# A change to a kernel

A Trainium2 kernel in raw Bass. Each change is traced through the code before it is run; then its result is given, and at the end why.

## The inputs

From the reference program:

~~~python
kernel_name = 'mk_xattn_ffn_d1_seqx_r2_7e6635'
~~~

The reference program's inputs, by name, type and shape:

~~~text
x: float32 [8, 512, 512]
ctx_1024: float32 [8, 77, 512]
mask_BxS_ff1: float32 [8, 512]
mask_BxS2_ik0: int32 [8, 77]
L0_xattn_Ws: float32 [512, 512]
L0_xattn_W: float32 [512, 512]
L0_xattn_w: float32 [512, 1]
L0_xattn_b: float32 [1, 512]
L0_xattn_Wcw: float32 [1, 512]
L0_xattn_bcw: float32 [1]
L0_xattn_Wcb: float32 [1, 512]
L0_xattn_bcb: float32 [1]
L0_ffn_gate_w: float32 [8, 512]
L0_ffn_gate_b: float32 [8]
L0_ffn_w1: float32 [8, 512, 2048]
L0_ffn_b1: float32 [8, 2048]
L0_ffn_w2: float32 [8, 2048, 512]
L0_ffn_b2: float32 [8, 512]
~~~

## The kernel

This version passes the check below. Parts that the changes do not touch are left out, as marked.

~~~python
import concourse.bass as bass
from concourse import mybir
from contextlib import ExitStack
def xattn_moe_kernel(nc, x, ctx, mask, Ws, W, w, b, Wcw, bcw, Wcb, bcb, gate_w, gate_b, w1, b1, w2, b2, out):
    fp32 = mybir.dt.float32
    i32 = mybir.dt.int32
    u32 = mybir.dt.uint32
    f32r = mybir.dt.float32r
    ALU = mybir.AluOpType
    ACT = mybir.ActivationFunctionType
    X = mybir.AxisListType.X
    ds = bass.ds
    P = 128
    B, S, D = x.shape
    T = ctx.shape[1]
    E, _, FF = w1.shape
    DC = D // P
    NI = S // P
    NF = FF // P
    TOK = B * S
    CAP = -(-5 * TOK // (4 * E))
    NS = CAP // P
    assert NS * P == CAP and NF % 8 == 0 and B % 2 == 0
    G = 4
    HALF = 32
    NG = -(-T // G)
    TP = NG * G
    HB_ = B // 2
    EPS = 1e-5
    NEG = 1e30
    BIG = 1.0e6
    MAGIC = 1597463007.0
    PAY = D + 4
    QF = 2
    NU = NF // QF
    NW = 4
    assert NU % 2 == 0 and NS == NW + 1 and NU >= 4
    buf = nc.dram_tensor("dispatched", (E * CAP, PAY), fp32, kind="Internal").ap()
    out_rows = out.rearrange("b s d -> (b s) d")
    st = ExitStack()
    with st:
        def sb(name, shape, dt=fp32):
            return st.enter_context(nc.sbuf_tensor(name, shape, dt))
        def sem(name):
            return st.enter_context(nc.semaphore(name))
        def phase():
            return st.enter_context(ExitStack())
        def part(stack, name, shape, dt=fp32):
            return stack.enter_context(nc.sbuf_tensor(name, shape, dt))[(slice(None),) * len(shape)]
        b1T = sb("b1T", [P, E * NF])
        tiles_ctl = sb("tiles_ctl", [1, E], i32)
        slot_idx = [sb(f"slot_idx{k}", [P, NI], u32) for k in (0, 1)]
        ident = sb("ident", [P, P])
        triu = sb("triu", [P, P])
        ones = sb("ones", [P, P])
        onesel = sb("onesel", [P, G, G])
        fold = sb("fold", [HALF + G, G])
        wsel = sb("wsel", [P, G, G])
        w_col = sb("w_col", [P, DC])
        b_col = sb("b_col", [P, DC])
        wc_col = sb("wc_col", [P, 2, DC])
        bc_col = sb("bc_col", [P, 2])
        gwT_high = sb("gwT_high", [P, DC, E], f32r)
        gwT_low = sb("gwT_low", [P, DC, E], f32r)
        gb_row = sb("gb_row", [P, E])
        mask_i = sb("mask_i", [T, B], i32)
        maskf = sb("maskf", [T, B])
        active = sb("active", [T, B])
        kpos = sb("kpos", [T, 4, B])
        t_index = sb("t_index", [P, 1])
        col_index = sb("col_index", [P, P])
        group_edge = sb("group_edge", [1, B, NG])
        past_edge = sb("past_edge", [1, B, NG])
        counts = sb("counts", [1, 4, B])
        ctl = sb("ctl", [1, 2, B], i32)
        erev = sb("erev", [P, E])
        ebase = sb("ebase", [P, E])
        tokid = sb("tokid", [P, NI])
        ln_st = sb("ln_st", [P, B, NI, 6])
        ln_mv = sb("ln_mv", [P, B, NI, 2])
        mean_x = sb("mean_x", [P, B, NI])
        var_x = sb("var_x", [P, B, NI])
# ... lines 83 to 100 left out
        onehot = sb("onehot", [P, NI, E])
        top = sb("top", [P, 2, NI])
        psum_e = sb("psum_e", [P, NI])
        run = sb("run", [P, NI + 1, E])
        cume = sb("cume", [P, 2, NI, E])
        pos = sb("pos", [P, 5, NI])
        out_idx = sb("out_idx", [P, NS], u32)
        load_n = sb("load_n", [1, 3, E])
        tile_edge = sb("tile_edge", [1, E, NS - 1])
        past_tile = sb("past_tile", [1, E, NS - 1])
        attention = phase()
        prelude = phase()
        Ws_sb = part(prelude, "Ws_sb", [P, DC, D])
        ctx_sb = part(prelude, "ctx_sb", [T, B, D])
        W_sb = part(prelude, "W_sb", [P, DC, D])
        perm = part(prelude, "perm", [T, B, T])
        wc_wide = part(prelude, "wc_wide", [P, 2, DC, P])
        ctxT = part(prelude, "ctxT", [P, DC, B, T])
        maskw = part(prelude, "maskw", [T, B, P])
        b1rows = part(prelude, "b1rows", [E * NF, P])
        gw_rows = part(prelude, "gw_rows", [E, D])
        blank = part(prelude, "blank", [P, PAY])
        prelude.close()
        h_ring = part(attention, "h_ring", [P, G, DC, S])
        partial = part(attention, "partial", [P, 2, S])
        rho_rows = part(attention, "rho_rows", [HALF + G, S])
        z = part(attention, "z", [P, NI, T])
        pw = part(attention, "pw", [P, 2, NI, T])
        pay = [part(attention, f"pay{k}", [P, NI, PAY]) for k in (0, 1)]
        logit_rows = part(attention, "logit_rows", [E, S])
        W_high = part(attention, "W_high", [P, DC, D], f32r)
        W_low = part(attention, "W_low", [P, DC, D], f32r)
        xn = part(attention, "xn", [P, NI, D])
        xnT_high = part(attention, "xnT_high", [P, DC, S], f32r)
        xnT_low = part(attention, "xnT_low", [P, DC, S], f32r)
        featT = [part(attention, f"featT{k}", [P, DC, S]) for k in (0, 1)]
        txtT = part(attention, "txtT", [P, DC, B, TP])
        bias_row = part(attention, "bias_row", [P, B, T])
        cw_row = part(attention, "cw_row", [P, B, T])
        cb_row = part(attention, "cb_row", [P, B, T])
        x_all = part(attention, "x_all", [P, B, NI, D])
        attention.close()
        experts = phase()
        w1s = [part(experts, f"w1s{k}", [P, DC, QF * P]) for k in (0, 1)]
        w2s = [part(experts, f"w2s{k}", [P, QF, D]) for k in (0, 1)]
        xin = part(experts, "xin", [P, 2, NS, PAY])
        hx = [part(experts, f"hx{k}", [P, D]) for k in (0, 1)]
        y_out = part(experts, "y_out", [P, NS, D])
        b2wide = part(experts, "b2wide", [P, 2, D])
# ... lines 150 to 158 left out
        PS = st.enter_context(nc.psum_tensor("PS", [P, 8, 512], fp32))
        bankA = [PS[:, q, :] for q in (0, 1, 6, 7)]
        bankP = [PS[:, 2, :], PS[:, 3, :]]
        bankR = [PS[q * HALF:q * HALF + G, 3, :] for q in (0, 1)]
        bankR_all = PS[0:HALF + G, 3, :]
        bankT = PS[:, 4, :]
# ... lines 165 to 169 left out
        s_mask = sem("mask_loaded")
        s_ctx = sem("keys_loaded")
        s_Ws = sem("key_projection_loaded")
        s_ldw = sem("small_weights_loaded")
        s_ldW = sem("W_loaded")
        s_x = [sem(f"x_loaded_{n}") for n in range(B)]
        s_blank = sem("slots_blanked")
        s_pre = sem("prelude_dve_step")
        s_preA = sem("prelude_bank_filled")
        s_preF = sem("prelude_bank_read")
        s_lateF = sem("gates_and_b1_read")
        s_preA2 = sem("attended_keys_counted")
        s_perm = sem("permutations_built")
        s_gw = sem("gate_weights_transposed")
        s_gwr = sem("gate_weights_in_sbuf")
        s_wide = sem("wide_columns_built")
        s_ctl = sem("group_counts_ready")
        s_xn = sem("xn_ready")
        s_xnhigh = sem("xnT_high_parts_ready")
        s_Wsplit = sem("W_split")
        s_clear = sem("psum_cleared")
        s_afull = sem("bankA_filled")
        s_afree = sem("bankA_read")
        s_h = sem("tanh_ready")
        s_sum = sem("partial_ready")
        s_gch = sem("partial_chain")
        s_hfree = sem("rho_key_done")
        s_rfree = sem("bankR_read")
        s_row = sem("rho_group_transposed")
        s_ep = sem("epilogue_chain")
        s_zs = sem("scores_shifted")
        s_exp = sem("exp_done")
        s_wsin = sem("gates_in_ready")
        s_ws = sem("gates_ready")
        s_x2 = sem("x2_ready")
        s_lprod = sem("logit_rows_in_psum")
        s_lrows = sem("logit_rows_ready")
        s_lraw = sem("raw_logits_ready")
        s_lread = sem("bankL_read")
        s_lgd = sem("logits_shifted")
        s_lge = sem("logits_exp_done")
        s_gsum = sem("exp_sums_ready")
        s_affine = sem("scale_and_offset_ready")
        s_lnx = sem("x_statistics_ready")
        s_run = sem("slot_chain")
        s_ready = sem("slots_computed")
        s_oh = sem("onehot_ready")
        s_cnt = sem("expert_counts_ready")
        s_slot = sem("slots_ready")
        s_store = [sem(f"x2_stored_{k}") for k in (0, 1)]
# ... lines 220 to 246 left out
        def z_half(rows, hf):
            return rows[:, hf * HB_:(hf + 1) * HB_, :].rearrange("p b t -> p (b t)")
        WIDE = NW * P
        HP = QF + 1
        FILLS = [s for p in range(NU // 2 - 1) for s in (p, p + 2)]
        assert sorted(set(FILLS)) == list(range(NS))
        PRE_FILLS = B + 2 + 2 * DC
        EPI_STEPS = 31
        RUN_STEPS = 14
        def wait_apart(engine, semaphore, value):
            value = value if isinstance(value, int) else engine.to_reg(value)
            engine.wait_ge(s_const, 1)
            engine.wait_ge(semaphore, value)
# ... lines 260 to 262 left out
            def load_x(n):
                sp.dma_start(x_all[:, n, :, :], x[n].rearrange("(i p) d -> p i d", p=P)).then_inc(s_x[n], 16)
# ... lines 265 to 272 left out
            def load_w1(e, i, k):
                sp.dma_start(w1s[k][:, :, :], w1[ds(e, 1), :, ds(i * QF * P, QF * P)]
                             .rearrange("e (c p) f -> p (e c) f", p=P)).then_inc(s_w1[k], 16)
            def load_w2(e, i, k):
                sp.dma_start(w2s[k][:, :, :], w2[ds(e, 1), ds(i * QF * P, QF * P), :]
                             .rearrange("e (g p) d -> p (e g) d", p=P)).then_inc(s_w2[k], 16)
            def batch(bb, k):
                sp.wait_ge(s_x2, bb + 1)
                sp.dma_start(out[bb].rearrange("(i p) d -> p i d", p=P), pay[k][:, :, 0:D]).then_inc(s_store[k], 16)
# ... lines 282 to 288 left out
            def load_rows(e):
                sp.dma_start(xin[:, ds(e % 2, 1), :, :].rearrange("p k s d -> p (k s) d"),
                             buf[ds(e * CAP, CAP), :].rearrange("(s p) d -> p s d", p=P)).then_inc(s_xin, 16)
                sp.dma_start(b2wide[:, ds(e % 2, 1), :].rearrange("p k d -> p (k d)"),
                             b2[ds(e, 1), :].broadcast_to([P, D])).then_inc(s_b2, 16)
# ... lines 294 to 300 left out
                def ahead(j, i, k, e_to, i_to, rows=False):
                    sp.wait_ge(s_w1l, j + 1)
                    load_w1(e_to, i_to, k)
                    if rows:
                        sp.wait_ge(s_yr, e * NS + 1)
                        load_rows(e + 1)
                    sp.wait_ge(s_w2l, j + 1)
                    load_w2(e_to, i_to, k)
# ... lines 309 to 324 left out
        def _(pool):
            pool.memset(ones[:, :], 1.0).then_inc(s_const, 1)
            pool.memset(ident[:, :], 0.0).then_inc(s_const, 1)
            pool.memset(blank[:, :], 0.0).then_inc(s_const, 1)
            pool.memset(onesel[:, :, :], 0.0).then_inc(s_const, 1)
            pool.memset(fold[:, :], 0.0).then_inc(s_const, 1)
            pool.memset(txtT[:, :, :, T:TP], 0.0).then_inc(s_const, 1)
            pool.memset(run[:, :, :], 0.0).then_inc(s_const, 1)
            pool.iota(col_index[:, :], pattern=[[1, P]], base=0, channel_multiplier=0,
# ... lines 334 to 349 left out
            pool.affine_select(out=triu[:, :], in_=ones[:, :], compare_op=ALU.is_ge, fill=0.0,
                               base=0, pattern=[[1, P]], channel_multiplier=-1).then_inc(s_const, 1)
            pool.affine_select(out=onesel[:, :, :], in_=onesel[:, :, :], compare_op=ALU.not_equal, fill=1.0,
                               base=0, pattern=[[1, G], [-1, G]], channel_multiplier=0).then_inc(s_const, 1)
            pool.affine_select(out=fold[:, :], in_=fold[:, :], compare_op=ALU.not_equal, fill=1.0,
# ... lines 355 to 369 left out
            def batch(bb, k):
                wait_apart(pool, s_lread, bb + 3)
                step = 0
                def link(ins):
                    nonlocal step
                    step += 1
                    ins.then_inc(s_run, 1)
                    wait_apart(pool, s_run, bb * RUN_STEPS + step)
                cnt, tot = counts_in[:, 0, :, :], counts_in[:, 1, :, :]
                link(pool.tensor_copy(run[:, 0, :], run[:, NI, :]))
                for i in range(NI):
                    link(pool.tensor_tensor(run[:, i + 1, :], run[:, i, :], tot[:, i, :], ALU.add))
                link(pool.tensor_tensor(cume[:, 0, :, :], cnt, run[:, 0:NI, :], ALU.add))
                pool.tensor_tensor(cume[:, 1, :, :], onehot[:, :, :],
                                   ebase[:, None, :].broadcast_to([P, NI, E]), ALU.mult)
                link(pool.tensor_tensor(cume[:, 0, :, :], cume[:, 0, :, :], onehot[:, :, :], ALU.mult))
                half = E // 2
                while half:
                    link(pool.tensor_tensor(cume[:, :, :, 0:half], cume[:, :, :, 0:half],
                                            cume[:, :, :, half:2 * half], ALU.add))
                    half //= 2
                before, base = cume[:, 0, :, 0], cume[:, 1, :, 0]
                pool.tensor_scalar(pos[:, 2, :], before, float(CAP), BIG, ALU.is_gt, ALU.mult)
                link(pool.tensor_tensor(pos[:, 0, :], before, base, ALU.add))
                link(pool.tensor_scalar(pos[:, 1, :], pos[:, 0, :], -1.0, None, ALU.add))
                link(pool.tensor_tensor(pos[:, 4, :], pos[:, 1, :], pos[:, 2, :], ALU.add))
                link(pool.tensor_copy(slot_idx[k][:, :], pos[:, 4, :]))
                assert step == RUN_STEPS, step
                pool.sem_inc(s_ready, 1)
                wait_apart(pool, s_x2, bb + 1)
                wait_apart(pool, s_slot, bb + 2)
                for i in range(NI):
                    pool.indirect_dma_start(buf, bass.IndirectOffsetOnAxis(ap=slot_idx[k][:, i:i + 1], axis=0),
                                            pay[k][:, i, :], None, bounds_check=E * CAP - 1,
                                            oob_is_err=False).then_inc(s_scat, 16)
                pool.wait_ge(s_scat, (bb + 1) * NI * 16)
                pool.sem_inc(s_payfree, 1)
# ... lines 407 to 420 left out
        def _(act):
            act.dma_start(gw_rows[:, :], gate_w).then_inc(s_ldw, 16)
            act.dma_start(b1rows[:, :], b1.rearrange("e (f p) -> (e f) p", p=P)).then_inc(s_ldw, 16)
            act.dma_start(w_col[:, :], w.rearrange("(c p) o -> p (c o)", p=P),
                          allow_slow_non_contiguous=True).then_inc(s_ldw, 16)
            act.dma_start(b_col[:, :], b.rearrange("o (c p) -> p (o c)", p=P),
# ... lines 427 to 434 left out
            def x_highs(n):
                for c in range(DC):
                    wait_apart(act, s_afull, n * 2 * DC + c + 1)
                    act.activation(xnT_high[:, c, :], bankA[c], ACT.Copy).then_inc(s_xnhigh, 1)
            def column(tensor, n, i):
                return tensor[:, ds(n, 1), i:i + 1].rearrange("p b i -> p (b i)")
            def normalise(n):
                for i in range(NI):
                    ins = act.activation(xn[:, i, :], x_all[:, ds(n, 1), i, :].rearrange("p b d -> p (b d)"),
                                         ACT.Identity, bias=column(shift_x, n, i),
                                         scale=column(rstd_x.bitcast(fp32), n, i))
                ins.then_inc(s_xn, 1)
            f = 0
            def filled():
                nonlocal f
                f += 1
                act.wait_ge(s_preA, f)
                return bankP[(f - 1) % 2]
# ... lines 453 to 458 left out
                act.activation(z_half(bias_row, hf), bk[:, 0:HB_ * T], ACT.Copy).then_inc(s_preF, 1)
            act.wait_ge(s_ldW, 16)
            act.activation(W_high[:, :, :], W_sb[:, :, :], ACT.Copy).then_inc(s_Wsplit, 1)
            act.wait_ge(s_ldw, 9 * 16)
            for c in range(DC):
                for hf in (0, 1):
                    bk = filled()
                    act.activation(txtT[:, c, hf * HB_:(hf + 1) * HB_, 0:T],
                                   bk[:, 0:HB_ * T].rearrange("p (b t) -> p b t", b=HB_),
                                   ACT.Identity, bias=b_col[:, c:c + 1]).then_inc(s_preF, 1)
            assert f == PRE_FILLS
            act.wait_ge(s_preF, PRE_FILLS)
            x_highs(0)
            act.wait_ge(s_Wsplit, 2)
            x_highs(1)
            act.wait_ge(s_lnx, 4)
            normalise(2)
            act.wait_ge(s_ctl, 1)
            def gate_exp(bb):
                act.wait_ge(s_lgd, bb + 1)
                act.activation(lge[:, :, :], lgd[:, :, :], ACT.Exp).then_inc(s_lge, 1)
            def batch(bb, ib, k, last):
                n = act.value_load(ctl[0:1, 0, ds(bb, 1)], min_val=1, max_val=NG)
                k0 = act.value_load(ctl[0:1, 1, ds(bb, 1)], min_val=0, max_val=B * NG)
                wait_apart(act, s_afree, 2 * DC * (bb + 1))
                with act.Fori(0, n) as g:
                    for t in range(G):
                        wait_apart(act, s_hfree, (k0 + g) * G + t + 1)
                        for c in range(DC):
                            ins = act.activation(h_ring[:, t, c, :], featT[k][:, c, :], ACT.Tanh,
                                                 bias=txtT[:, c, ds(bb, 1), ds(g * G + t, 1)].rearrange("p b t -> p (b t)"))
                        ins.then_inc(s_h, 1)
                if not last:
                    x_highs(bb + 2)
                act.wait_ge(s_zs, bb + 1)
                act.activation(z[:, :, :], z[:, :, :], ACT.Exp).then_inc(s_exp, 1)
                gate_exp(bb)
                if not last:
                    normalise((bb + 3) % B)
                act.wait_ge(s_wsin, bb + 1)
                for m in (0, 1):
                    act.activation(ws[:, m, :], ws_in[:, m, :], ACT.Tanh, bias=bc_col[:, m:m + 1]).then_inc(s_ws, 1)
                act.wait_ge(s_payfree, bb + 1)
                act.wait_ge(s_store[k], ib * 16 + 16)
                wait_apart(act, s_affine, bb + 1)
                for i in range(NI):
                    ins = act.activation(pay[k][:, i, 0:D], x_all[:, ds(bb, 1), i, :].rearrange("p b d -> p (b d)"),
                                         ACT.Identity, bias=affine[:, 1, i:i + 1], scale=affine[:, 0, i:i + 1])
                ins.then_inc(s_x2, 1)
            with act.Fori(0, HB_ - 1) as i:
                for k in (0, 1):
                    batch(2 * i + k, i, k, False)
            for k in (0, 1):
                batch(B - 2 + k, HB_ - 1, k, True)
            gate_exp(B)
            act.wait_ge(s_tiles, 1)
            def w1_high(j, k, n):
                act.wait_ge(s_w1[k], (n + 1) * 16)
                act.wait_ge(s_up, HP * j + HP)
                act.activation(w1h[k][:, :, :], w1s[k][:, :, :], ACT.Copy).then_inc(s_w1h, 1)
            def w2_high(j, k, n):
                act.wait_ge(s_w2[k], (n + 1) * 16)
                act.wait_ge(s_dn, j + 1)
                act.activation(w2h[k][:, :, :], w2s[k][:, :, :], ACT.Copy).then_inc(s_w2h, 1)
            def hidden(j):
                for m in range(HP):
                    act.wait_ge(s_hl, HP * j + m + 1)
                    wait_apart(act, s_up, HP * (j + 2) + m + 1)
                    for f in ([m] if m < QF else range(QF)):
                        if m < QF:
                            src, cols = bankH[f], slice(0, WIDE)
                        else:
                            src, cols = bankH4[:, f * P:(f + 1) * P], slice(WIDE, CAP)
                        ins = act.activation(relu_out[:, f, cols], src, ACT.Relu, bias=b1T[:, ds(j * QF + f, 1)])
                    ins.then_inc(s_hf, 1)
            def x_high(fill, e, s, bank):
                act.wait_ge(s_xf, fill + 1)
                act.activation(xh[:, ds(e % 2, 1), :, ds(s * P, P)].rearrange("p k c n -> p (k c) n"),
                               bankH[bank].rearrange("p (c n) -> p c n", c=DC), ACT.Copy).then_inc(s_xh, 1)
# ... lines 538 to 540 left out
            def first_turn(e):
                w1_high(e * NU + 1, 1, e * (NU // 2))
                hidden(e * NU)
                w2_high(e * NU, 0, e * (NU // 2))
# ... lines 545 to 582 left out
        def _(dve):
            def wait(engine, semaphore, value):
                engine.wait_ge(semaphore, value)
            class Chain:
                def __init__(self, semaphore, base):
                    self.semaphore, self.base, self.n = semaphore, base, 0
                def link(self, ins, apart=False):
                    self.n += 1
                    ins.then_inc(self.semaphore, 1)
                    (wait_apart if apart else wait)(dve, self.semaphore, self.base + self.n)
            dve.sem_inc(s_rfree, 1)
            dve.sem_inc(s_hfree, G)
            dve.sem_inc(s_yr, 1)
            dve.sem_inc(s_ready, 1)
# ... lines 597 to 599 left out
            dve.sem_inc(s_dn, 2)
            pre = Chain(s_pre, 0)
            dve.wait_ge(s_mask, 16)
            dve.wait_ge(s_const, 20)
# ... lines 604 to 609 left out
            pre.link(dve.scalar_tensor_tensor(kpos[:, 0, :], bankT[0:T, B:2 * B], t_index[0:T, 0:1], kpos[:, 3, :],
                                              ALU.add, ALU.subtract))
            pre.link(dve.scalar_tensor_tensor(kpos[:, 1, :], kpos[:, 3, :], -1.0, kpos[:, 0, :],
                                              ALU.add, ALU.subtract))
            pre.link(dve.tensor_tensor(kpos[:, 2, :], kpos[:, 1, :], active[:, :], ALU.mult))
            pre.link(dve.tensor_tensor(kpos[:, 3, :], kpos[:, 2, :], kpos[:, 0, :], ALU.add))
            for n in range(B):
                dve.tensor_scalar(maskw[:, n, :], ones[0:T, :], maskf[:, n:n + 1], None, ALU.mult)
# ... lines 618 to 620 left out
            pre.link(dve.tensor_tensor(past_edge[:, :, :], counts[:, 0, :][:, :, None].broadcast_to([1, B, NG]),
                                       group_edge[:, :, :], ALU.is_gt))
            pre.link(dve.tensor_reduce(counts[:, 1, :], past_edge[:, :, :], X, ALU.add))
            pre.link(dve.tensor_scalar(counts[:, 1, :], counts[:, 1, :], 1.0, None, ALU.max))
            pre.link(dve.tensor_tensor_scan(counts[:, 2, :], ones[0:1, 0:B], counts[:, 1, :], 0.0,
                                            ALU.mult, ALU.add))
            pre.link(dve.tensor_tensor(counts[:, 3, :], counts[:, 2, :], counts[:, 1, :], ALU.subtract))
            pre.link(dve.tensor_copy(ctl[:, 0, :], counts[:, 1, :]))
            pre.link(dve.tensor_copy(ctl[:, 1, :], counts[:, 3, :]))
            dve.nop().then_inc(s_ctl, 1)
            pre.link(dve.memset(bankT, 0.0))
            def rsqrt(chain, y_bits, var, n):
                v, t0, t1 = rsq_v[:, n, :], rsq_t[:, 0, n, :], rsq_t[:, 1, n, :]
                y = y_bits.bitcast(fp32)
                chain.link(dve.tensor_scalar(v, var, EPS, None, ALU.add))
                chain.link(dve.tensor_scalar(y_bits, v.bitcast(i32), -0.5, MAGIC, ALU.mult, ALU.add))
                for _ in range(3):
                    chain.link(dve.tensor_tensor(t0, y, y, ALU.mult))
                    chain.link(dve.scalar_tensor_tensor(t1, t0, -0.5, v, ALU.mult, ALU.mult))
                    chain.link(dve.scalar_tensor_tensor(y, t1, 1.5, y, ALU.add, ALU.mult))
                return y, v
            def moments(chain, batches):
                for n in batches:
                    dve.wait_ge(s_x[n], 16)
                    for i in range(NI):
                        ins = dve.bn_stats(ln_st[:, n, i, :], x_all[:, n, i, :])
                chain.link(ins)
                for n in batches:
                    for i in range(NI):
                        ins = dve.bn_aggr(ln_mv[:, n, i, :], ln_st[:, n, i, :])
                chain.link(ins)
                some = slice(batches[0], batches[-1] + 1)
                dve.tensor_copy(mean_x[:, some, :], ln_mv[:, some, :, 0])
                chain.link(dve.tensor_copy(var_x[:, some, :], ln_mv[:, some, :, 1]))
                y, v = rsqrt(chain, rstd_x[:, some, :], var_x[:, some, :], some)
                dve.scalar_tensor_tensor(shift_x[:, some, :], mean_x[:, some, :], -1.0, y, ALU.mult, ALU.mult)
                chain.link(dve.tensor_tensor(std_x[:, some, :], v, y, ALU.mult))
                dve.sem_inc(s_lnx, 1)
            def one(tensor, n):
                return tensor[:, ds(n, 1), :].rearrange("p b i -> p (b i)")
            def normalise(n):
                for i in range(NI):
                    ins = dve.tensor_scalar(xn[:, i, :], x_all[:, ds(n, 1), i, :].rearrange("p b d -> p (b d)"),
                                            one(mean_x, n)[:, i:i + 1], one(rstd_x.bitcast(fp32), n)[:, i:i + 1],
                                            ALU.subtract, ALU.mult)
                ins.then_inc(s_xn, 1)
            def x_lows(n):
                for c in range(DC):
                    wait_apart(dve, s_xnhigh, n * DC + c + 1)
                    dve.tensor_tensor(xnT_low[:, c, :], bankA[c], xnT_high[:, c, :].bitcast(fp32), ALU.subtract)\
                       .then_inc(s_afree, 1)
            def logit_evac(n):
                wait_apart(dve, s_lprod, n + 1)
                dve.tensor_copy(logit_rows[:, :], bankL[0:E, :]).then_inc(s_lrows, 1)
            def evac_f(n, k, c):
                wait_apart(dve, s_afull, n * 2 * DC + DC + c + 1)
                dve.tensor_copy(featT[k][:, c, :], bankA[c]).then_inc(s_afree, 1)
            def read_raw(n):
                dve.wait_ge(s_lraw, n + 1)
                dve.tensor_copy(lraw[n][:, :, :], rawL).then_inc(s_lread, 1)
            moments(pre, [0])
            normalise(0)
            moments(pre, [1])
            dve.wait_ge(s_Wsplit, 1)
            dve.tensor_tensor(W_low[:, :, :], W_sb[:, :, :], W_high[:, :, :].bitcast(fp32), ALU.subtract)\
               .then_inc(s_Wsplit, 1)
            dve.wait_ge(s_ldw, 9 * 16)
            for m in (0, 1):
                for c in range(DC):
                    dve.tensor_scalar(wc_wide[:, m, c, :], ones[:, :], wc_col[:, m, c:c + 1], None, ALU.mult)
            dve.tensor_scalar(wsel[:, :, :], onesel[:, :, :], w_col[:, 0:1], None, ALU.mult).then_inc(s_wide, 1)
            moments(pre, list(range(2, B - 2)))
            x_lows(0)
            dve.wait_ge(s_afull, DC)
            normalise(1)
            moments(pre, list(range(B - 2, B)))
            dve.wait_ge(s_preF, B + 2)
            pre.link(dve.tensor_scalar(bias_row[:, :, :], bias_row[:, :, :], -1.0, NEG, ALU.add, ALU.mult))
            for c in range(DC):
                evac_f(0, 0, c)
            dve.wait_ge(s_gw, 1)
            gate_psum = bankP[1][:, 0:DC * E].rearrange("p (c e) -> p c e", c=DC)
            pre.link(dve.tensor_copy(gwT_high[:, :, :], gate_psum))
            dve.tensor_tensor(gwT_low[:, :, :], gate_psum, gwT_high[:, :, :].bitcast(fp32), ALU.subtract)\
               .then_inc(s_gwr, 1)
            logit_evac(0)
            read_raw(0)
            x_lows(1)
            logit_evac(1)
            read_raw(1)
            late = 0
            for which in (cw_row, cb_row):
                for hf in (0, 1):
                    late += 1
                    dve.wait_ge(s_preA, PRE_FILLS + late)
                    dve.tensor_copy(z_half(which, hf), bankP[late % 2][:, 0:HB_ * T]).then_inc(s_lateF, 1)
            dve.wait_ge(s_preA, PRE_FILLS + late + 1)
            dve.tensor_copy(b1T[:, :], bankP[(late + 1) % 2][:, 0:E * NF]).then_inc(s_lateF, 1)
            def groups(bb, k, next_features):
                if next_features:
                    for c in range(DC - 1):
                        evac_f(bb + 1, 1 - k, c)
                n = dve.value_load(ctl[0:1, 0, ds(bb, 1)], min_val=1, max_val=NG)
                k0 = dve.value_load(ctl[0:1, 1, ds(bb, 1)], min_val=0, max_val=B * NG)
                if next_features:
                    evac_f(bb + 1, 1 - k, DC - 1)
                with dve.Fori(0, n) as g:
                    kk = k0 + g
                    for t in range(G):
                        dve.wait_ge(s_h, kk * G + t + 1)
                        dve.wait_ge(s_hfree, kk * G + t + 3)
                        chain = Chain(s_gch, kk * 2 * G + 2 * t)
                        part = partial[:, t % 2, :]
                        chain.link(dve.tensor_scalar(part, h_ring[:, t, 1, :], w_col[:, 1:2], None, ALU.mult))
                        chain.link(dve.scalar_tensor_tensor(part, h_ring[:, t, 2, :], w_col[:, 2:3], part,
                                                            ALU.mult, ALU.add))
                        dve.scalar_tensor_tensor(part, h_ring[:, t, 3, :], w_col[:, 3:4], part,
                                                 ALU.mult, ALU.add).then_inc(s_sum, 1)
                        if t == 0:
                            rows(kk + bb, kk)
                rows(k0 + n + bb, k0 + n)
                dve.wait_ge(s_row, k0 + n + bb + 2)
            def rows(copy, kk):
                dve.wait_ge(s_hfree, kk * G + G)
                dve.wait_ge(s_row, copy + 1)
                dve.tensor_copy(rho_rows[:, :], bankR_all)\
                   .then_inc(s_rfree, 1)
            def gates_of_experts(bb, k):
                dve.wait_ge(s_lge, bb + 1)
                dve.tensor_reduce(psum_e[:, :], lge[:, :, :], X, ALU.add).then_inc(s_gsum, 1)
                wait_apart(dve, s_gsum, bb + 1)
                dve.reciprocal(pay[k][:, :, D + 2], psum_e[:, :]).then_inc(s_slot, 1)
            def epilogue(bb, ib, k, last):
                ep = Chain(s_ep, bb * EPI_STEPS)
                rT = bankT.rearrange("p (i t) -> p i t", i=NI)[:, :, G:G + T]
                def key_row(r):
                    return r[:, ds(bb, 1), :].broadcast_to([P, NI, T])
                ep.link(dve.tensor_tensor(z[:, :, :], rT, key_row(bias_row), ALU.add))
                ep.link(dve.tensor_reduce(mx[:, :], z[:, :, :], X, ALU.max))
                dve.tensor_tensor(z[:, :, :], z[:, :, :], mx[:, :][:, :, None].broadcast_to([P, NI, T]),
                                  ALU.subtract).then_inc(s_zs, 1)
                if not last:
                    x_lows(bb + 2)
                dve.wait_ge(s_exp, bb + 1)
                dve.tensor_reduce(nd[:, 0, :], z[:, :, :], X, ALU.add)
                ep.link(dve.tensor_tensor(pw[:, 0, :, :], z[:, :, :], key_row(cw_row), ALU.mult))
                ep.link(dve.tensor_tensor(pw[:, 1, :, :], z[:, :, :], key_row(cb_row), ALU.mult))
                dve.reciprocal(rden[:, :], nd[:, 0, :])
                ep.link(dve.tensor_reduce(nd[:, 1:3, :], pw[:, :, :, :], X, ALU.add))
                dve.tensor_tensor(ws_in[:, :, :], nd[:, 1:3, :], rden[:, None, :].broadcast_to([P, 2, NI]),
                                  ALU.mult).then_inc(s_wsin, 1)
# ... lines 772 to 779 left out
                ep.link(dve.tensor_tensor(tmp, gate, rstd, ALU.mult))
                dve.tensor_scalar(scale, tmp, 1.0, None, ALU.add)
                ep.link(dve.tensor_tensor(sq, tmp, mean, ALU.mult))
                ep.link(dve.tensor_tensor(offset, shift, sq, ALU.subtract))
                dve.sem_inc(s_affine, 1)
                dve.wait_ge(s_payfree, bb + 1)
                ep.link(dve.tensor_tensor(sq, scale, scale, ALU.mult))
                dve.tensor_tensor(pay[k][:, :, D], mean, shift, ALU.add)
                ep.link(dve.tensor_tensor(tmp, sq, var, ALU.mult))
                y, _ = rsqrt(ep, rstd_2[:, :, :], tmp[:, None, :], slice(0, 1))
# ... lines 790 to 795 left out
                ep.link(dve.tensor_tensor(lg[:, :, :], raw, to_h2[:, :, None].broadcast_to([P, NI, E]), ALU.mult))
                ep.link(dve.tensor_tensor(lg[:, :, :], lg[:, :, :], gb_row[:, None, :].broadcast_to([P, NI, E]), ALU.add))
                ep.link(dve.tensor_reduce(top[:, 0, :], lg[:, :, :], X, ALU.max))
                top_wide = top[:, 0, :][:, :, None].broadcast_to([P, NI, E])
# ... lines 800 to 804 left out
                dve.tensor_tensor(onehot[:, :, :], eq[:, :, :], top[:, 1, :][:, :, None].broadcast_to([P, NI, E]),
                                  ALU.is_equal).then_inc(s_oh, 1)
                ep.link(dve.tensor_scalar(pos[:, 3, :], tokid[:, :], float(S), None, ALU.add))
                ep.link(dve.tensor_copy(tokid[:, :], pos[:, 3, :]))
                dve.wait_ge(s_cnt, bb + 1)
# ... lines 810 to 824 left out
            gates_of_experts(B, 1)
            fin = Chain(s_fin, 0)
            dve.wait_ge(s_ready, B + 1)
            fin.link(dve.tensor_copy(load_n[:, 0, :], run[0:1, NI, :]))
            fin.link(dve.tensor_tensor(past_tile[:, :, :], load_n[:, 0, :][:, :, None].broadcast_to([1, E, NS - 1]),
                                       tile_edge[:, :, :], ALU.is_gt))
            fin.link(dve.tensor_reduce(load_n[:, 1, :], past_tile[:, :, :], X, ALU.add))
            dve.tensor_scalar(tiles_ctl[:, :], load_n[:, 1, :], 1.0, None, ALU.add).then_inc(s_tiles, 1)
            dve.memset(PS[:, :, :], 0.0).then_inc(s_clear, 1)
            def rows_of(e):
                return xin[:, ds(e % 2, 1), :, :].rearrange("p k s d -> p (k s) d")
            def w1_low(j, k):
                dve.wait_ge(s_w1h, j + 1)
                dve.tensor_tensor(w1l[k][:, :, :], w1s[k][:, :, :], w1h[k][:, :, :].bitcast(fp32), ALU.subtract)\
                   .then_inc(s_w1l, 1)
            def w2_low(j, k):
                dve.wait_ge(s_w2h, j + 1)
                dve.tensor_tensor(w2l[k][:, :, :], w2s[k][:, :, :], w2h[k][:, :, :].bitcast(fp32), ALU.subtract)\
                   .then_inc(s_w2l, 1)
            def hidden(j, k):
                for m in range(HP):
                    part_of = (slice(None), m, slice(0, WIDE)) if m < QF else (slice(None), slice(None), slice(WIDE, CAP))
                    src, high, low = relu_out[part_of], hh[k][part_of], hl[k][part_of]
                    dve.wait_ge(s_dn, j + 1)
                    dve.wait_ge(s_hf, HP * (j + 1) + m + 1)
                    dve.tensor_copy(high, src).then_inc(s_hh, 1)
                    dve.wait_ge(s_hh, HP * j + m + 1)
                    dve.tensor_tensor(low, src, high.bitcast(fp32), ALU.subtract).then_inc(s_hl, 1)
            def x_rows(fills, e, s, b):
                dve.wait_ge(s_xin, (e + 1) * 16)
                if fills is not None:
                    dve.wait_ge(s_xf, fills)
                rows = rows_of(e)
                tile = lambda a, z: rows[:, ds(s, 1), a:z].rearrange("p s d -> p (s d)")
                dve.tensor_scalar(hx[b][:, :], tile(0, D), tile(D, D + 1), tile(D + 1, D + 2),
                                  ALU.subtract, ALU.mult).then_inc(s_hx, 1)
            def x_low(fill, e, s, bank):
                dve.wait_ge(s_xh, fill + 1)
                cols = [q[:, ds(e % 2, 1), :, ds(s * P, P)].rearrange("p k c n -> p (k c) n") for q in (xh, xl)]
                dve.tensor_tensor(cols[1], bankH[bank].rearrange("p (c n) -> p c n", c=DC), cols[0].bitcast(fp32),
                                  ALU.subtract).then_inc(s_xl, 1)
            def residual(e):
                dve.wait_ge(s_b2, (e + 1) * 16)
                dve.wait_ge(s_yfree, e + 1)
                rows = rows_of(e)
                b2e = b2wide[:, ds(e % 2, 1), :].rearrange("p k d -> p (k d)")
                for s in range(NS):
                    dve.scalar_tensor_tensor(y_out[:, s, :], b2e, rows[:, s, D + 2:D + 3], rows[:, s, 0:D],
                                             ALU.mult, ALU.add)
                dve.tensor_copy(out_idx[:, :], rows[:, :, D + 3]).then_inc(s_u, 1)
            def finish(e):
                rows = rows_of(e)
                dve.wait_ge(s_u, e + 1)
                dve.wait_ge(s_dn, (e + 1) * NU + 2)
                for s in range(NS):
                    dve.scalar_tensor_tensor(y_out[:, s, :], bankY[:, s, :], rows[:, s, D + 2:D + 3], y_out[:, s, :],
                                             ALU.mult, ALU.add).then_inc(s_yr, 1)
            def first_turn(e):
                w1_low(e * NU + 1, 1)
                hidden(e * NU, 0)
                w2_low(e * NU, 0)
# ... lines 886 to 922 left out
        def _(pe):
# ... lines 924 to 927 left out
            def transposed(n):
                pe.wait_ge(s_xn, n + 1)
                for c in range(DC):
                    if not (isinstance(n, int) and n == 0):
                        wait_apart(pe, s_afree, n * 2 * DC - DC + c + 1)
                    for i in range(NI):
                        ins = pe.transpose(bankA[c][:, i * P:(i + 1) * P], xn[:, i, c * P:(c + 1) * P], ident[:, :])
                    ins.then_inc(s_afull, 1)
            def logit_products(n):
                if not (isinstance(n, int) and n == 0):
                    pe.wait_ge(s_lread, n)
                wait_apart(pe, s_xnhigh, n * DC + DC)
                for m, (gt, xt) in enumerate(((gwT_high, xnT_high), (gwT_low, xnT_high), (gwT_high, xnT_low))):
                    if m == 2:
                        wait_apart(pe, s_afree, n * 2 * DC + DC)
                    for c in range(DC):
                        ins = pe.matmul(bankL[0:E, :], gt[:, c, :], xt[:, c, :],
                                        start=(m == 0 and c == 0), stop=(m == 2 and c == DC - 1))
                ins.then_inc(s_lprod, 1)
            def raw_logits(n):
                wait_apart(pe, s_lrows, n + 1)
                for i in range(NI):
                    ins = pe.matmul(bankL[:, i * E:(i + 1) * E], logit_rows[:, i * P:(i + 1) * P],
                                    ident[0:E, 0:E], start=True, stop=True)
                ins.then_inc(s_lraw, 1)
            def project(n, chunks):
                wait_apart(pe, s_afree, n * 2 * DC + DC)
                for c2 in chunks:
                    for m, (wt, xt) in enumerate(((W_high, xnT_high), (W_low, xnT_high), (W_high, xnT_low))):
                        for c in range(DC):
                            ins = pe.matmul(bankA[c2], wt[:, c, c2 * P:(c2 + 1) * P], xt[:, c, :],
                                            start=(m == 0 and c == 0), stop=(m == 2 and c == DC - 1))
                    ins.then_inc(s_afull, 1)
            pe.wait_ge(s_ctx, 16)
            pe.wait_ge(s_perm, 1)
            f = 0
            def bank():
                nonlocal f
                f += 1
                if f > 2:
                    pe.wait_ge(s_preF, f - 2)
                return bankP[(f - 1) % 2]
# ... lines 970 to 981 left out
            def keys(c, hf):
                return ctxT[:, c, hf * HB_:(hf + 1) * HB_, :].rearrange("p b t -> p (b t)")
# ... lines 984 to 1007 left out
            raw_logits(1)
            pe.wait_ge(s_wide, 1)
            late = 0
            for m in (0, 1):
                for hf in (0, 1):
                    late += 1
                    if late > 2:
                        pe.wait_ge(s_lateF, late - 2)
                    for c in range(DC):
                        ins = pe.matmul(bankP[late % 2][:, 0:HB_ * T], wc_wide[:, m, c, :], keys(c, hf),
                                        start=(c == 0), stop=(c == DC - 1))
                    ins.then_inc(s_preA, 1)
            pe.wait_ge(s_lateF, late - 1)
            pe.transpose(bankP[(late + 1) % 2][:, 0:E * NF], b1rows[:, :], ident[:, :]).then_inc(s_preA, 1)
            pe.wait_ge(s_lateF, late + 1)
            pe.wait_ge(s_ctl, 1)
            def tokens_first(copy, g):
                wait_apart(pe, s_rfree, copy + 2)
                for i in range(NI):
                    ins = pe.matmul(bankT[:, ds(g * G + i * P, G)], rho_rows[:, i * P:(i + 1) * P],
                                    fold[:, :], start=True, stop=True)
                ins.then_inc(s_row, 1)
            def batch(bb, k, last, next_features=True):
                if next_features:
                    project(bb + 1, [DC - 1])
                n = pe.value_load(ctl[0:1, 0, ds(bb, 1)], min_val=1, max_val=NG)
                k0 = pe.value_load(ctl[0:1, 1, ds(bb, 1)], min_val=0, max_val=B * NG)
                with pe.Fori(0, n) as g:
                    kk = k0 + g
                    wait_apart(pe, s_rfree, kk + bb + 2)
                    direct, summed = bankR
                    for t in range(G):
                        wait_apart(pe, s_h, kk * G + t + 1)
                        pe.matmul(direct, wsel[:, t, :], h_ring[:, t, 0, :], start=(t == 0), stop=(t == G - 1))
                        wait_apart(pe, s_sum, kk * G + t + 1)
                        pe.matmul(summed, onesel[:, t, :], partial[:, t % 2, :], start=(t == 0),
                                  stop=(t == G - 1)).then_inc(s_hfree, 1)
                        if t == 0:
                            tokens_first(kk + bb, g)
                tokens_first(k0 + n + bb, n)
                if not last:
                    transposed(bb + 2)
                    logit_products(bb + 2)
                    project(bb + 2, range(DC - 1))
                    raw_logits(bb + 2)
                pe.wait_ge(s_oh, bb + 1)
                pe.wait_ge(s_lread, bb + 2)
                oh = onehot[:, :, :].rearrange("p i e -> p (i e)")
                pe.matmul(bankL[:, NI * E:2 * NI * E], triu[:, :], oh, start=True, stop=True)
                pe.matmul(bankL[:, 2 * NI * E:3 * NI * E], ones[:, :], oh, start=True, stop=True).then_inc(s_cnt, 1)
            with pe.Fori(0, HB_ - 1) as i:
                for k in (0, 1):
                    batch(2 * i + k, k, False)
            for k in (0, 1):
                batch(B - 2 + k, k, True, next_features=(k == 0))
            pe.wait_ge(s_tiles, 1)
            pe.wait_ge(s_clear, 1)
            def by_tiles(n, emit):
                with pe.If(n < NW):
                    emit(NW - 1)
                with pe.Else():
                    with pe.If(n < NS):
                        emit(NW)
                    with pe.Else():
                        emit(NS)
            def fill(n, b, j=None):
                pe.wait_ge(s_hx, n + 1)
                if j is None:
                    if n > 1:
                        pe.wait_ge(s_xl, n - 1)
                else:
                    pe.wait_ge(s_hf, HP * (j + 1) + b + 1)
                for c in range(DC):
                    ins = pe.transpose(bankH[b][:, c * P:(c + 1) * P], hx[b][:, c * P:(c + 1) * P], ident[:, :])
                ins.then_inc(s_xf, 1)
            def up(e, j, k, n, fills):
# ... lines 1084 to 1086 left out
                def product(dst, f, a, z):
                    for c in range(DC):
                        for m, (wt, xt) in enumerate(((w1h, xh), (w1h, xl), (w1l, xh))):
                            ins = pe.matmul(dst, wt[k][:, c, f * P:(f + 1) * P],
                                            xt[:, ds(e % 2, 1), c, a:z].rearrange("p k n -> p (k n)"),
                                            start=(c == 0 and m == 0), stop=(c == DC - 1 and m == 2))
                    return ins
                def emit(tiles):
                    wide = min(tiles, NW) * P
                    for f in range(QF):
                        product(bankH[f][:, 0:wide], f, 0, wide).then_inc(s_up, 1)
                    if tiles > NW:
                        for f in range(QF):
                            ins = product(bankH4[:, f * P:(f + 1) * P], f, WIDE, CAP)
                        ins.then_inc(s_up, 1)
                    else:
                        pe.matmul(bankH4[:, 0:P], w1h[k][:, 0, 0:P],
                                  xh[:, ds(e % 2, 1), 0, WIDE:CAP].rearrange("p k n -> p (k n)"),
                                  start=True, stop=True).then_inc(s_up, 1)
                by_tiles(n, emit)
            def down(j, k, n, first=False, between=None):
                pe.wait_ge(s_w2l, j + 1)
                pe.wait_ge(s_hl, HP * (j + 2))
                def emit(tiles):
                    for f in range(QF):
                        if f == QF - 1 and between is not None:
                            between()
                        for s in range(tiles):
                            for m, (ht, wt) in enumerate(((hh, w2h), (hh, w2l), (hl, w2h))):
                                ins = pe.matmul(bankY[:, s, :], ht[k][:, f, s * P:(s + 1) * P], wt[k][:, f, :],
                                                start=(first and f == 0 and m == 0), stop=True,
                                                skip_group_check=True)
                    ins.then_inc(s_dn, 1)
# ... lines 1120 to 1126 left out
                def pair(j, b):
                    up(e, j, 0, n, b)
                    if not last:
                        fill(b, 0, j)
                    down(j - 1, 1, n, between=None if last else lambda: fill(b + 1, 1, j))
                    up(e, j + 1, 1, n, base if last else b + 2)
                    down(j, 0, n)
# ... lines 1134 to 1146 left out
_INS = ['x', 'ctx_1024', 'mask_BxS2_ik0', 'L0_xattn_Ws', 'L0_xattn_W', 'L0_xattn_w', 'L0_xattn_b', 'L0_xattn_Wcw',
        'L0_xattn_bcw', 'L0_xattn_Wcb', 'L0_xattn_bcb', 'L0_ffn_gate_w', 'L0_ffn_gate_b', 'L0_ffn_w1', 'L0_ffn_b1',
        'L0_ffn_w2', 'L0_ffn_b2']
def kernel(**inputs):
# ... lines 1151 to 1156 left out
    for name in _INS:
        a = _np.ascontiguousarray(inputs[name])
        arrays[f"in_{name}_dram"] = a
        args.append(nc.dram_tensor(f"in_{name}_dram", a.shape, _mybir.dt.from_np(a.dtype), kind="ExternalInput").ap())
    shape = inputs['x'].shape
    out = nc.dram_tensor("out_0_dram", shape, _mybir.dt.float32, kind="ExternalOutput").ap()
# ... lines 1163 to 1166 left out
~~~

## The check

Each version is built for the chip and then run in the instruction-level simulator with its race detector on. The run must end, and the outputs must be finite and agree with the reference within bounds. A version can fail by a data race, a semaphore race, a deadlock, NaN or inf, wrong values, a read of memory that it has not written, or a refusal by the build. The simulator fills memory that was never written with NaN and refuses most reads of bytes that still belong to an earlier tile.

## Change 1, to the kernel above

~~~diff
--- before.py
+++ after.py
@@ -55,7 +55,7 @@
         ones = sb("ones", [P, P])
         onesel = sb("onesel", [P, G, G])
         fold = sb("fold", [HALF + G, G])
-        wsel = sb("wsel", [P, G, G])
+        wsel = sb("wsel", [P, DC, G, G])
         w_col = sb("w_col", [P, DC])
         b_col = sb("b_col", [P, DC])
         wc_col = sb("wc_col", [P, 2, DC])
@@ -122,7 +122,6 @@
         blank = part(prelude, "blank", [P, PAY])
         prelude.close()
         h_ring = part(attention, "h_ring", [P, G, DC, S])
-        partial = part(attention, "partial", [P, 2, S])
         rho_rows = part(attention, "rho_rows", [HALF + G, S])
         z = part(attention, "z", [P, NI, T])
         pw = part(attention, "pw", [P, 2, NI, T])
@@ -191,8 +190,7 @@
         s_afull = sem("bankA_filled")
         s_afree = sem("bankA_read")
         s_h = sem("tanh_ready")
-        s_sum = sem("partial_ready")
-        s_gch = sem("partial_chain")
+        s_sum = sem("tanh_argument_ready")
         s_hfree = sem("rho_key_done")
         s_rfree = sem("bankR_read")
         s_row = sem("rho_group_transposed")
@@ -480,14 +478,10 @@
             def batch(bb, ib, k, last):
                 n = act.value_load(ctl[0:1, 0, ds(bb, 1)], min_val=1, max_val=NG)
                 k0 = act.value_load(ctl[0:1, 1, ds(bb, 1)], min_val=0, max_val=B * NG)
-                wait_apart(act, s_afree, 2 * DC * (bb + 1))
                 with act.Fori(0, n) as g:
                     for t in range(G):
-                        wait_apart(act, s_hfree, (k0 + g) * G + t + 1)
-                        for c in range(DC):
-                            ins = act.activation(h_ring[:, t, c, :], featT[k][:, c, :], ACT.Tanh,
-                                                 bias=txtT[:, c, ds(bb, 1), ds(g * G + t, 1)].rearrange("p b t -> p (b t)"))
-                        ins.then_inc(s_h, 1)
+                        wait_apart(act, s_sum, (k0 + g) * G + t + 1)
+                        act.activation(h_ring[:, t, :, :], h_ring[:, t, :, :], ACT.Tanh).then_inc(s_h, 1)
                 if not last:
                     x_highs(bb + 2)
                 act.wait_ge(s_zs, bb + 1)
@@ -688,7 +682,9 @@
             for m in (0, 1):
                 for c in range(DC):
                     dve.tensor_scalar(wc_wide[:, m, c, :], ones[:, :], wc_col[:, m, c:c + 1], None, ALU.mult)
-            dve.tensor_scalar(wsel[:, :, :], onesel[:, :, :], w_col[:, 0:1], None, ALU.mult).then_inc(s_wide, 1)
+            for c in range(DC):
+                ins = dve.tensor_scalar(wsel[:, c, :, :], onesel[:, :, :], w_col[:, c:c + 1], None, ALU.mult)
+            ins.then_inc(s_wide, 1)
             moments(pre, list(range(2, B - 2)))
             x_lows(0)
             dve.wait_ge(s_afull, DC)
@@ -717,27 +713,23 @@
             dve.wait_ge(s_preA, PRE_FILLS + late + 1)
             dve.tensor_copy(b1T[:, :], bankP[(late + 1) % 2][:, 0:E * NF]).then_inc(s_lateF, 1)
             def groups(bb, k, next_features):
-                if next_features:
-                    for c in range(DC - 1):
-                        evac_f(bb + 1, 1 - k, c)
                 n = dve.value_load(ctl[0:1, 0, ds(bb, 1)], min_val=1, max_val=NG)
                 k0 = dve.value_load(ctl[0:1, 1, ds(bb, 1)], min_val=0, max_val=B * NG)
-                if next_features:
-                    evac_f(bb + 1, 1 - k, DC - 1)
+                wait_apart(dve, s_afree, 2 * DC * (bb + 1))
                 with dve.Fori(0, n) as g:
                     kk = k0 + g
                     for t in range(G):
-                        dve.wait_ge(s_h, kk * G + t + 1)
-                        dve.wait_ge(s_hfree, kk * G + t + 3)
-                        chain = Chain(s_gch, kk * 2 * G + 2 * t)
-                        part = partial[:, t % 2, :]
-                        chain.link(dve.tensor_scalar(part, h_ring[:, t, 1, :], w_col[:, 1:2], None, ALU.mult))
-                        chain.link(dve.scalar_tensor_tensor(part, h_ring[:, t, 2, :], w_col[:, 2:3], part,
-                                                            ALU.mult, ALU.add))
-                        dve.scalar_tensor_tensor(part, h_ring[:, t, 3, :], w_col[:, 3:4], part,
-                                                 ALU.mult, ALU.add).then_inc(s_sum, 1)
-                        if t == 0:
+                        wait_apart(dve, s_hfree, kk * G + t + 1)
+                        for c in range(DC):
+                            ins = dve.tensor_scalar(h_ring[:, t, c, :], featT[k][:, c, :],
+                                                    txtT[:, c, ds(bb, 1), ds(g * G + t, 1)].rearrange("p b t -> p (b t)"),
+                                                    None, ALU.add)
+                        ins.then_inc(s_sum, 1)
+                        if t == G - 1:
                             rows(kk + bb, kk)
+                if next_features:
+                    for c in range(DC):
+                        evac_f(bb + 1, 1 - k, c)
                 rows(k0 + n + bb, k0 + n)
                 dve.wait_ge(s_row, k0 + n + bb + 2)
             def rows(copy, kk):
@@ -1035,13 +1027,12 @@
                 with pe.Fori(0, n) as g:
                     kk = k0 + g
                     wait_apart(pe, s_rfree, kk + bb + 2)
-                    direct, summed = bankR
                     for t in range(G):
                         wait_apart(pe, s_h, kk * G + t + 1)
-                        pe.matmul(direct, wsel[:, t, :], h_ring[:, t, 0, :], start=(t == 0), stop=(t == G - 1))
-                        wait_apart(pe, s_sum, kk * G + t + 1)
-                        pe.matmul(summed, onesel[:, t, :], partial[:, t % 2, :], start=(t == 0),
-                                  stop=(t == G - 1)).then_inc(s_hfree, 1)
+                        for c in range(DC):
+                            ins = pe.matmul(bankR[c % 2], wsel[:, c, t, :], h_ring[:, t, c, :],
+                                            start=(t == 0 and c < 2), stop=(t == G - 1 and c > 1))
+                        ins.then_inc(s_hfree, 1)
                         if t == 0:
                             tokens_first(kk + bb, g)
                 tokens_first(k0 + n + bb, n)
~~~

### Trace

1. The hunks, in order.
 - `wsel` grows from [P, G, G] to [P, DC, G, G].
 - `partial` [P, 2, S] leaves the `attention` phase.
 - `s_gch` goes and `s_sum` is renamed.
 - ACT `batch` drops the waits on `s_afree` and `s_hfree`, waits on `s_sum`, and applies Tanh in place on `h_ring`.
 - DVE builds `wsel` for four c.
 - DVE `groups` writes featT + txtT into `h_ring`, calls `rows` at t == G-1, and runs `evac_f` after the loop.
 - PE runs four matmuls per key into `bankR[c % 2]` and increments `s_hfree` once.

2. Sizes. The four banks of `bankA` and `bankA[c]` copied to width S give S = 512, D = 512, DC = 4, NI = 4. `NS == NW + 1` gives CAP = 640 = 5·B·512/(4E), so B = E. The halving loop wants E to be a power of two. `moments(pre, list(range(2, B - 2)))` rules out B = 4, and `x_all` at 8 KiB per batch rules out 16. So B = E = 8. The pad memset `txtT[:, :, :, T:TP]` implies that T is not a multiple of 4.

3. Can the ring deadlock? `s_hfree` starts at 4. Group 0: DVE waits 1, 2, 3, 4 and passes. `rows(0, 0)` waits `s_hfree` >= 4 and `s_row` >= 1 (its initial increment is in an omitted line; the old code needed the same value), then raises `s_rfree` to 2. PE waits `s_rfree` >= 2 and passes. Group 1: DVE t=0 waits 5, given by PE key 0; t=3 waits 8, given by the last key of group 0. `rows` then waits `s_row` >= 2, given by `tokens_first(0, 0)`, and releases PE at `s_rfree` >= 3. In a middle group kk the values are 4kk+1 to 4kk+4, the same pattern. At the batch end `rows(k0 + n + bb, k0 + n)` waits 4(k0+n)+4, which is every key. No cycle appears.

4. Can `rows` read bankR while PE writes it? At t=3 of group kk, PE has finished kk-1 and stands at `wait_apart(pe, s_rfree, kk + bb + 2)`. The read comes first, so bank 3 has one user at a time. Overwriting `rho_rows` waits for the `s_row` of the previous `tokens_first`.

5. Slots of `h_ring`. DVE writes slot t, `s_sum` releases ACT, ACT rewrites it, `s_h` releases PE, and `s_hfree` releases DVE one lap later. Each count is 4kk+t+1. Neither `s_sum` nor `s_h` has a printed initial increment, and their old waits used these same values. The handoffs are all ordered.

6. Does DVE see featT? `evac_f` is a DVE write read later by DVE, and the Trainium skill's Vector engine page says the drain does not make such a read safe. `wait_apart(dve, s_afree, 2 * DC * (bb + 1))` covers it: for bb=0 the value 8 is reached after x_lows(0) and evac(0); for bb=1 the value 16 comes after x_lows(1) and evac(1), now at the tail of groups(0). The last batch needs 64, and evac(7) gives it.

7. Does the late `evac_f` block PE? PE issues `project(bb + 1, [DC - 1])` before its loop, so the `s_afull` value is available. `transposed(bb + 2)` waits for `evac_f` through `s_afree`, and DVE evacuates before its last `rows`. ACT `x_highs(bb + 2)` waits for those transposes, which follow the projection in PE order. It closes.

8. DVE now reads `txtT`, written by ACT; which edge orders it? ACT executes `act.wait_ge(s_preF, PRE_FILLS)` and then `x_highs(0)`; DVE `x_lows(0)` waits on `s_xnhigh`. That chain orders ACT's txtT writes before groups(0). The pad columns come from Pool, before the DVE wait `s_const` >= 20.

9. PE arithmetic: c=0,2 go to partitions 0-3 and c=1,3 to 32-35. Start is at t=0 with c<2, stop at t=3 with c>1. These are separate quadrants, so one start does not clear the other's bits. `fold` sums both. `wsel[:, c]` carries w for chunk c, and `s_wide` is on the last build. The values are right.

10. Addresses: `prelude` is closed before `attention` is filled, so both start at one base. Bytes per partition of the prelude: Ws_sb 8192, ctx_sb 16384, W_sb 8192, perm 32T, wc_wide 4096, ctxT 128T, maskw 4096, b1rows 512, gw_rows 2048, blank 2064. It ends at 45584 + 160T.
 Attention before: h_ring 32768, partial 4096, rho_rows 2048, z and pw 48T, two pay of 8256. `logit_rows` starts at about 55424 + 48T and W_high at about 57472 + 48T.
 After: these start at about 51328 + 48T and 53376 + 48T.

11. Which T? For T=77, a common text length that is not a multiple of 4 and fits the 4T <= 512 columns of a bank, the old prelude ends at 57904 and `logit_rows` began at 59136. Everything from `logit_rows` on lay clear, with 1232 bytes to spare. Now `logit_rows` is 55040-57088 and W_high 57088-65280. `blank` is 55840-57904 and gw_rows 53792-55840. W_high overlaps `blank` for any T from 70 up; `logit_rows` overlaps it for smaller T too.

12. Is the overlap ordered? ACT writes W_high right after `act.wait_ge(s_ldW, 16)`. `blank` is zeroed by Pool and, by the name `s_blank` ("slots_blanked"), is the source of the DMA that clears `buf`: 5120 rows of 2064 bytes, about 10.5 MB. At roughly 360 GB/s that takes near 30 µs, far longer than the 1 MiB load of W. The printed ACT lines have no wait on `s_blank`. The DMA and its waits are in omitted lines, so a hidden wait cannot be excluded. Old W_high needed none, since it lay past `blank`.

13. The other shifted tensors: rho_rows now lies on perm, z on the end of perm and wc_wide, pw on wc_wide, pay0 on the end of wc_wide and ctxT, and pay1 on ctxT, maskw, b1rows and gw_rows. Their first writes follow DVE's waits for the late `s_preA` fills, after PE finished those operands. `h_ring` keeps its place over Ws_sb, ctx_sb and W_sb, which are read by then. `logit_rows` over gw_rows is covered by `dve.wait_ge(s_gw, 1)`; over `blank` no printed wait covers it.

14. Weighing. The handshake and the arithmetic hold. The fault expected is the side effect of removing 4096 bytes: ACT's early write of W_high, and then DVE's write of `logit_rows`, land in `blank` while the clearing DMA may still read it. Forecast: the race detector reports that pair first. The doubt lies in the unseen waits on `s_blank` and in T.

Verdict before the run: it fails with a data race (chance of passing: 30 in 100).

### Result

The version failed with a data race.

~~~text
RaceCondition: Single-core race (core 0)
READ(blank) without proper synchronization with prior op WRITE(W_high) which is Activation instruction #20, but this READ is only synchronized with Activation instructions through #0. The current op is SDMA packets on SWDGE queue 0 (qPoolDynamic) engines 0,1,2,3,4,5,6,7,8,9,10,11,12,13,14,15 (#0 on engine 0).
Prior Instruction I-659 : ACT Activation wait:S[W_loaded]>=16 out=[dt.float32r@W_high_set:[[2048, 128], [1, 2048]]] in=[dt.float32@W_sb_set:[[2048, 128], [1, 2048]], 0, 1, 0] func=ActivationFunctionType.Copy  update:S[W_split]++1
Current Instruction I-355 :  PL DMACopy wait:S[x_loaded_7]>=16 out=[dt.float32@dispatched_set:[[516, 128], [66048, 40], [1, 516]]] in=[dt.float32@blank_set:[[516, 128], [0, 40], [1, 516]]] queue=qPoolDynamic mode=Copy oob_is_err=True cce_op=AluOpType.bypass single_packet=False ant_dge_precooked=False  update:S[slots_blanked]+=16
~~~

## Trying a fix

Steps 10 to 12 found this: Activation #20 (I-659) writes `W_high` on `W_loaded` alone, while Pool's DMA I-355 has yet to read `blank`. A repair must move `W_high` and `logit_rows` past `blank` again; a space before `rho_rows` restores the other overlaps too.

~~~diff
--- before.py
+++ after.py
@@ -123,4 +123,5 @@
         prelude.close()
         h_ring = part(attention, "h_ring", [P, G, DC, S])
+        part(attention, "spacer", [P, 2, S - 24])
         rho_rows = part(attention, "rho_rows", [HALF + G, S])
         z = part(attention, "z", [P, NI, T])
~~~

The spacer takes 3904 bytes, and `wsel` grew by 192, so the later attention tensors return to their old absolute addresses and the old space total. Against the prelude they start 192 bytes lower. With T likely 77, `logit_rows` still clears `blank` by 1040 bytes and `W_high` by more. The risks are another T, an unseen boundary inside 192 bytes, or a second fault in the new handshake; the printed counts close, which favours a pass. Chance of passing: 77 in 100.

The patched version passed the check.

The run confirms that the patched version, which was not run on a chip, passes with the spacer in place. It cures the overlap at these shapes without a wait, and gives up the space that `partial` freed. "A repair must move `W_high`" is too strong: an ordering edge before the write could also serve, if it closes no cycle. "restores the other overlaps too" is not exact: they return shifted by 192 bytes. T = 77 needed no guess: the input list gives `ctx_1024` as [8, 77, 512].

## Why change 1 failed

The rule, from the message, is that a read of bytes which another engine writes needs an ordering edge. `prelude` and `attention` share a base, and ACT writes `W_high` after only `act.wait_ge(s_ldW, 16)`. Before the change, distance alone protected these lines: no edge was needed while the two tensors were disjoint.

A chip could be harmed too. The engines are unsynchronized, so the DMA can copy pieces of W into slots meant to hold the values of `blank`; with T = 77 the shared 816 bytes include the last columns of each row.

The trace in hindsight. The forecast of a data race was right, and steps 10 to 12 decided it. The bases hold on a recount: 45584 + 160T for the end of `blank` against about 53376 + 48T for `W_high`, with overlap from T = 70. Step 11 rested on a guessed T, and step 12 on left-out Pool lines and the name `s_blank`. The result settles the second doubt: no hidden wait orders the pair. The DMA is held by `x_loaded_7`, so step 12's 30 µs estimate was not needed. The message's 40 by 128 rows confirm the 5120 rows and, with CAP = 640, E = 8. The second overlap named, `logit_rows` over `blank`, was not reported by the failing run. The patched version lacks it for T = 77, since `logit_rows` starts at 58944 from the base and `blank` ends at 57904.

To carry over. When a change adds, deletes or resizes a tensor in either of two phases that share space, recompute which tensors of the later phase overlap which of the earlier one, and for each new overlap look for an ordering edge, direct or through other engines, from the last reads and writes of the old tensor to the first write of the new one.
